# A change to a kernel

A Trainium2 kernel in Tile. Each change is traced through the code before it is run; then its result is given, and at the end why.

## The inputs

From the reference program:

~~~python
kernel_name = 'mk_adj_resnorm_d4_adj_512_45ee3c'
~~~

The reference program's inputs, by name, type and shape:

~~~text
x: float32 [2708, 512]
adj: float32 [2708, 2708]
L0_gnn_W: float32 [512, 512]
L0_gnn_b: float32 [512]
L1_gnn_W: float32 [512, 512]
L1_gnn_b: float32 [512]
L2_gnn_W_stack: float32 [2, 512, 1024]
L3_gnn_W: float32 [8, 512, 64]
L3_gnn_b: float32 [8, 64]
~~~

## The kernel

This version passes the check below. Parts that the changes do not touch are left out, as marked.

~~~python
from contextlib import ExitStack
import concourse.bass as bass
import concourse.tile as tile
from concourse import mybir
from concourse.masks import make_identity
from concourse._compat import with_exitstack
FP = mybir.dt.float32
FR = mybir.dt.float32r
BF = mybir.dt.bfloat16
I32 = mybir.dt.int32
U8 = mybir.dt.uint8
AF = mybir.ActivationFunctionType
ALU = mybir.AluOpType
AX = mybir.AxisListType
PSUM = bass.MemoryType.PSUM
DRAM = bass.MemoryType.DRAM
P = 128
N = 2708
D = 512
NB = 22
NP = NB * P
DC = D // P
BANK = 512
CH = [(0, 512), (512, 512), (1024, 512), (1536, 512), (2048, 384), (2432, 276)]
GROUPS = [(0, 4), (4, 8), (8, 12), (12, 16), (16, 19), (19, 22)]
GW = 256
NG = NP // GW
SW = 452
SCHUNKS = [(c, min(SW, N - c)) for c in range(0, N, SW)]
QUARTERS, QW = 4, P // 4
ONLY, REST = 2, 4
LISTS = QUARTERS * ONLY + REST
PAD = 16
FAR = 4096
PAGES, WIDES = 82, 11
TWO = 3
LISTED = (3, 4, 5)
WORD = 16
ROW = D + sum(-(-CH[k][1] // WORD) for k in LISTED)
LN_EPS = 1e-5
DEG_EPS = 1e-8
SLOPE = 0.01
def word_at(i, q):
    return D + (i * P - CH[LISTED[0]][0] + q * QW) // WORD
def rows_of(i):
    return min(P, N - i * P)
class Ordered:
    def __init__(self, tc):
        self.tc, self.last = tc, {}
        for name in ("tensor", "vector", "scalar", "gpsimd", "sync"):
            setattr(self, name, OrderedEngine(self, getattr(tc.nc, name)))
class OrderedEngine:
    def __init__(self, owner, engine):
        self.owner, self.engine = owner, engine
    def __getattr__(self, name):
        call = getattr(self.engine, name)
        def issue(*args, **kw):
            ins = call(*args, **kw)
            engine, last = ins.ins.engine, self.owner.last
            if engine in last:
                self.owner.tc.add_manual_dep(
                    ins.ins,
                    last[engine],
                    mybir.DependencyInfo(
                        mybir.DependencyClass.NoSync, mybir.DependencyReason.DATA
                    ),
                    reason="order of issue",
                )
            last[engine] = ins.ins.name
            return ins
        return issue
class Kernel:
    def __init__(self, ctx, tc, x_in, x_t, adj, adj_t, w0, b0, w1, b1, w2, w2_t, w3, b3, out):
# ... lines 74 to 79 left out
        const = ctx.enter_context(tc.tile_pool(name="const", bufs=1))
        self.small = ctx.enter_context(tc.tile_pool(name="small", bufs=4))
        scratch = ctx.enter_context(tc.tile_pool(name="scratch", bufs=1, space=DRAM))
        tile_ = lambda name, shape, dt: const.tile(shape, dt, tag=name, name=name)
# ... lines 84 to 100 left out
        self.saved = [
            [scratch.tile([P, D], FP, tag=f"x{s}_{i}", name=f"x{s}_{i}") for i in range(NB)]
            for s in range(2)
        ]
        self.rows3 = scratch.tile([NP, ROW], FP, tag="rows3", name="rows3")
        self.saved.append([self.rows3[i * P : (i + 1) * P, :D] for i in range(NB)])
        self.between = [
            scratch.tile([P, D], FP, tag=f"y_{i}", name=f"y_{i}") for i in range(NB)
        ]
        self.masks = [
            scratch.tile([P, NB, w], U8, tag=f"mask{k}", name=f"mask{k}")
            for k, (_, w) in enumerate(CH)
        ]
        self.turned = [
            [
                scratch.tile([P, DC, w], FP, tag=f"t{s}_{k}", name=f"t{s}_{k}")
                for k, (_, w) in enumerate(CH)
            ]
            for s in range(2)
# ... lines 120 to 166 left out
    def load_w(self, pool, src, width, name, bufs=1):
        w = pool.tile([P, DC, width], FP, tag="w", name=name, bufs=bufs)
        self.nc.gpsimd.dma_start(w, src.rearrange("(c p) f -> p c f", p=P))
        return w
    def rsqrt(self, dst, src, eps, nc=None):
        nc = nc or self.nc
        p, n = dst.shape
        v = self.small.tile([P, 4], FP, tag="rs_v", name="rs_v")[:p, :n]
        y = self.small.tile([P, 4], FP, tag="rs_y", name="rs_y")[:p, :n]
        t = self.small.tile([P, 4], FP, tag="rs_t", name="rs_t")[:p, :n]
# ... lines 177 to 183 left out
    def layernorm(self, dst, r, nc=None):
        nc = nc or self.nc
        p = r.shape[0]
        st = self.small.tile([P, 6], FP, tag="ln_st", name="ln_st")[:p]
        mv = self.small.tile([P, 2], FP, tag="ln_mv", name="ln_mv")[:p]
        rstd = self.small.tile([P, 1], FP, tag="ln_r", name="ln_r")[:p]
        nc.vector.bn_stats(st, r)
        nc.vector.bn_aggr(mv, st)
        self.rsqrt(rstd, mv[:, 1:2], LN_EPS, nc)
        nc.vector.tensor_scalar(dst, r, mv[:, 0:1], rstd, ALU.subtract, ALU.mult)
    def transposed(self, pool, src, name):
        ps = pool.tile([P, DC, P], FP, tag="tr", name=f"tr_{name}")
        for c in range(DC):
            self.nc.tensor.transpose(ps[:, c, :], src[:, bass.ts(c, P)], self.ident)
        return ps
    def times_w(self, pool, src, w, lo, name):
        ps = pool.tile([P, D], FP, tag="mm", name=f"mm_{name}")
        for c in range(DC):
            self.nc.tensor.matmul(
                ps, src[:, c, :], w[:, c, lo : lo + D], start=(c == 0), stop=(c == DC - 1)
            )
        return ps
    def attention(self, before, after):
        nc, tc, small = self.nc, self.tc, self.small
        with ExitStack() as ctx:
            pool = lambda name, bufs, **kw: ctx.enter_context(
                tc.tile_pool(name=name, bufs=bufs, **kw)
# ... lines 211 to 215 left out
            x = [gat.tile([P, D], FP, tag=f"x{i}", name=f"x{i}") for i in range(NB)]
            z = [gat.tile([P, D], FP, tag=f"z{i}", name=f"z{i}") for i in range(NB)]
            for i in range(NB):
                nc.gpsimd.dma_start(x[i], before[i])
            wst = gat.tile([P, DC, N], FP, tag="wst", name="wst")
            smat = [gat.tile([P, NP], FP, tag=f"s{k}", name=f"s{k}") for k in range(2)]
            for s in smat:
                nc.gpsimd.memset(s[:, N:], 0.0)
            def scores(i):
                s = smat[i % 2]
                mx = small.tile([P, len(SCHUNKS)], FP, tag="mx", name=f"mx{i}")
                ps = self.transposed(ps_tr, z[i], f"wh{i}")
                wht = turned.tile([P, DC, P], FP, tag="t", name=f"wht{i}")
                nc.vector.tensor_copy(wht, ps)
                for k, (c0, cw) in enumerate(SCHUNKS):
                    sp = ps_mm.tile([P, D], FP, tag="mm", name=f"sp{i}_{k}")
# ... lines 232 to 249 left out
            def softmax(i, mx):
                s = smat[i % 2]
                nmax = small.tile([P, 1], FP, tag="nmax", name=f"nmax{i}")
                den = small.tile([P, 1], FP, tag="den", name=f"den{i}")
                rden = small.tile([P, 1], FP, tag="rden", name=f"rden{i}")
# ... lines 255 to 257 left out
                for c0, cw in SCHUNKS:
                    a = adjp.tile([P, SW], FP, tag="a", name=f"gat_a{i}_{c0}")
# ... lines 260 to 262 left out
            def weigh(i):
                s = smat[i % 2]
                acc = ps_acc.tile([P, D], FP, tag="acc", name=f"acc2_{i}")
                groups = [list(range(c, min(c + 4, NB))) for c in range(0, NB, 4)]
                def turn_group(k):
                    ps = ps_tr.tile([P, 4, P], FP, tag="tr", name=f"etr{i}_{k}")
                    et = etp.tile([P, 4, P], FP, tag="et", name=f"et{i}_{k}")
                    n = len(groups[k])
                    for q, c in enumerate(groups[k]):
                        nc.tensor.transpose(ps[:, q, :], s[:, bass.ts(c, P)], self.ident)
                    if k % 2:
                        nc.vector.tensor_copy(et[:, :n, :], ps[:, :n, :])
                    else:
                        nc.scalar.copy(et[:, :n, :], ps[:, :n, :])
                    return et
                et = turn_group(0)
                for k, group in enumerate(groups):
                    ahead = turn_group(k + 1) if k + 1 < len(groups) else None
                    for q, c in enumerate(group):
                        nc.tensor.matmul(
                            acc, et[:, q, :], z[c], start=(c == 0), stop=(c == NB - 1)
# ... lines 284 to 286 left out
            def finish(i, acc, rden, last):
                r = rows.tile([P, D], FP, tag="row", name=f"r2_{i}")
                nc.vector.scalar_tensor_tensor(r, acc, rden, x[i], ALU.mult, ALU.add)
                if not last:
                    nc.vector.scalar_tensor_tensor(x[i], r, SLOPE, r, ALU.mult, ALU.max)
                    return
                first = rows.tile([P, D], FP, tag="before", name=f"xb{i}", bufs=2)
                nc.gpsimd.dma_start(first, before[i])
                nc.vector.scalar_tensor_tensor(r, r, SLOPE, r, ALU.mult, ALU.max)
                nc.vector.tensor_add(r, r, first)
                self.layernorm(x[i], r)
                nc.gpsimd.dma_start(after[i], x[i])
            for layer in range(2):
                w = self.load_w(wpool, self.w2[layer], 2 * D, f"w_2{layer}")
                for i in range(NB):
                    ps = self.transposed(ps_tr, x[i], f"x{i}")
                    xt = turned.tile([P, DC, P], FP, tag="t", name=f"xt{i}")
                    nc.scalar.copy(xt, ps)
                    ws = rows.tile([P, D], FP, tag="row", name=f"ws{i}")
# ... lines 306 to 319 left out
    def general(self):
        nc, tc, small = self.nc, self.tc, self.small
        ones, ones_b, rdeg, dis = self.ones[:, 0:1], self.ones_b[:, 0:1], self.rdeg, self.dis
        def layer(number, source, weights, scale, bias, epilogue):
            with ExitStack() as ctx:
                pool = lambda name, bufs, **kw: ctx.enter_context(
                    tc.tile_pool(name=name, bufs=bufs, **kw)
# ... lines 327 to 332 left out
                bt = zp.tile([P, D], FP, tag="bias", name=f"g_b{number}")
                nc.gpsimd.dma_start(bt, bias.partition_broadcast(P))
                x = [zp.tile([P, D], FP, tag=f"x{i}", name=f"g_x{i}") for i in range(NB)]
                z = [zp.tile([P, D], FP, tag=f"z{i}", name=f"g_z{i}") for i in range(NB)]
                for i in range(NB):
                    nc.gpsimd.dma_start(x[i], source[i])
                for i in range(NB):
                    xt = turned.tile([P, DC, P], FP, tag="t", name=f"g_xt{i}")
                    nc.scalar.copy(xt, self.transposed(ps_tr, x[i], f"g_x{i}"))
                    ps = self.times_w(ps_mm, xt, w, 0, f"g_z{i}")
                    if scale is None:
                        nc.scalar.copy(z[i], ps)
                    else:
                        nc.scalar.activation(z[i], ps, AF.Copy, scale=scale[:, i : i + 1])
                def count(g, at):
                    some = ap.tile([P, NB, GW], BF, tag="some", name=f"some{g}", bufs=1)
                    part = ap.tile([P, GW], FP, tag="part", name=f"part{g}")
# ... lines 350 to 353 left out
                    def rest():
                        for j in range(GW // P):
                            i = g * (GW // P) + j
                            ps = ps_mm.tile([P, 2], FP, tag="mm", name=f"deg{i}")
                            for c in range(NB):
                                nc.tensor.matmul(
                                    ps[:, 0:1],
                                    some[:, c, bass.ts(j, P)],
                                    ones_b,
                                    start=(c == 0),
                                    stop=(c == NB - 1),
                                )
                            nc.tensor.matmul(
                                ps[:, 1:2], part[:, bass.ts(j, P)], ones, start=True, stop=True
                            )
                            deg = small.tile([P, 2], FP, tag="deg", name=f"deg_sb{i}")
                            nc.vector.tensor_copy(deg, ps)
                            nc.vector.tensor_scalar_max(deg[:, 0:1], deg[:, 0:1], 1.0)
                            nc.vector.reciprocal(rdeg[:, i : i + 1], deg[:, 0:1])
                            self.rsqrt(dis[:, i : i + 1], deg[:, 1:2], DEG_EPS)
                    return rest
                for g in range(NG):
                    at = ap.tile([P, NB, GW], FP, tag="at", name=f"g_at{number}_{g}")
# ... lines 377 to 381 left out
                    for j in range(GW // P):
                        i = g * (GW // P) + j
                        acc = ps_acc.tile([P, D], FP, tag="acc", name=f"g_acc{number}_{i}")
# ... lines 385 to 394 left out
                        r = rows.tile([P, D], FP, tag="row", name=f"g_r{number}_{i}")
                        o = rows.tile([P, D], FP, tag="o", name=f"g_o{number}_{i}")
                        epilogue(i, acc, bt, x[i], z[i], r, o)
        def end0(i, acc, bt, x, z, r, o):
            nc.vector.tensor_add(r, acc, z)
            nc.vector.scalar_tensor_tensor(r, r, rdeg[:, i : i + 1], z, ALU.mult, ALU.add)
            nc.vector.tensor_add(r, r, bt)
            nc.vector.scalar_tensor_tensor(r, r, 0.0, x, ALU.max, ALU.add)
            self.layernorm(o, r)
            nc.gpsimd.dma_start(self.saved[0][i], o)
        def end1(i, acc, bt, x, z, r, o):
            nc.vector.scalar_tensor_tensor(r, acc, dis[:, i : i + 1], bt, ALU.mult, ALU.add)
            nc.vector.tensor_add(r, r, x)
            self.layernorm(o, r)
            nc.gpsimd.dma_start(self.saved[1][i], o)
        def end3(i, acc, bt, x, z, r, o):
            nc.vector.tensor_add(r, acc, bt)
            nc.vector.tensor_add(r, r, x)
            self.layernorm(o, r)
            n = rows_of(i)
            nc.gpsimd.dma_start(self.out[i * P : i * P + n, :], o[:n, :])
# ... lines 416 to 420 left out
    def other_weights(self):
        nc = self.nc
        with self.tc.tile_pool(name="ps_bad", bufs=1, space=PSUM) as ps_bad:
            total = self.small.tile([P, 1], FP, tag="bad_sum", name="bad_sum")
            nc.vector.tensor_reduce(total, self.bad, AX.X, ALU.add)
            ps = ps_bad.tile([P, 1], FP, tag="bad", name="bad_ps")
            nc.tensor.matmul(ps, self.ones, total, start=True, stop=True)
            flag = self.small.tile([P, 1], I32, tag="flag", name="flag")
            nc.vector.tensor_scalar_min(flag, ps, 1.0)
        return nc.values_load(flag[0:1, 0:1])
def blocks_of(k):
    c0, cw = CH[k]
    return [(c0 // P + q, q * P, min(P, cw - q * P)) for q in range(-(-cw // P))]
def lists_of(i):
    if rows_of(i) <= QW:
        return [[QUARTERS * ONLY]] + [[t] for t in range(ONLY)]
    rest = [[QUARTERS * ONLY + t] for t in range(REST)]
    return rest + [[q * ONLY + t for q in range(QUARTERS)] for t in range(ONLY)]
def cost(columns):
    return 4 * columns / 2400
class Layer:
    def __init__(self, number, source, weights, bias):
        self.number, self.source, self.weights, self.bias = number, source, weights, bias
        self.hi, self.lo = [None] * NB, [None] * NB
        self.rows = [None] * NB
        self.acc, self.ht, self.done, self.part = {}, {}, {}, {}
        self.begun = {}
        self.loaded = set()
class Run:
    def __init__(self, *layers):
        self.layers, self.before, self.phase = layers, None, 0
        self.seq = [
            (ly, k, g) for ly in layers for k in range(len(CH)) for g in range(len(GROUPS))
        ]
class Fast:
    def __init__(self, kernel):
        self.k, self.tc = kernel, kernel.tc
        self.nc = Ordered(kernel.tc)
    def page(self, name, dtype=FP, shape=(P, BANK)):
        return self.pages.tile(list(shape), dtype, tag="page", name=name)
    def wide(self, name, shape=(P, D + P)):
        return self.wides.tile(list(shape), FP, tag="wide", name=name)
    def bank(self, half, name, shape=(P, BANK)):
        return self.banks[half % 2].tile(list(shape), FP, tag="bank", name=name)
    def run(self):
        kernel, nc = self.k, self.nc
        with ExitStack() as ctx:
            pool = lambda name, bufs, **kw: ctx.enter_context(
                self.tc.tile_pool(name=name, bufs=bufs, reuse_waits="tile", **kw)
            )
            self.pages, self.wides = pool("pages", PAGES), pool("wides", WIDES)
            self.small, self.lists = pool("small_f", 4), pool("lists", 1)
            self.banks = [pool(f"banks{h}", 4, space=PSUM) for h in range(2)]
            given = [kernel.x_in[bass.ts(i, P), :] for i in range(NB)]
            l0 = Layer(0, given, kernel.w0, kernel.b0)
            l1 = Layer(1, kernel.saved[0], kernel.w1, kernel.b1)
            l3 = Layer(3, kernel.saved[2], kernel.w3, kernel.b3)
            self.attention = attention = Attention(self)
            self.jobs, self.due, self.other, self.beats = [], None, 1, 0
            run = Run(l0, l1)
            for t in range(len(run.seq)):
                self.step(run, t)
            attention.project(attention.layers[0], 0)
            for g in range(3):
                self.ends(run, g)
                if g == 1:
                    attention.project(attention.layers[0], 1)
            run = Run(l3)
            run.seq = [(l3, k, g) for k in range(TWO) for g in range(4)]
            run.seq += [(l3, k, g) for k in range(TWO) for g in (4, 5)]
            attention.run(self.early(run))
            for j in range(*GROUPS[5]):
                l3.rows[j] = attention.made[j]
            listed = Listed(self, l3)
            listed.run(self.rest(run, listed))
    def work(self, engine):
        while self.jobs:
            job = self.jobs[0][1]
            if self.due is None:
                self.due = next(job)
            if self.due != engine:
                return
            self.due = next(job, None)
            if self.due is not None:
                return
            self.jobs.pop(0)
    def beat(self):
        self.beats += 1
        if self.beats % 3 != 1:
            self.work(("DVE", "", "PE")[self.beats % 3])
    def packed(self, k):
        while self.jobs and self.jobs[0][0] <= k:
            self.work("PE")
            self.work("DVE")
    def early(self, run):
        seq = run.seq
        yield True
        self.load(*seq[0])
        self.load(*seq[1])
        yield True
        self.prepare(*seq[0])
        yield True
        for t in range(4 * TWO):
            ly, k, g = seq[t]
            if t < 2:
                self.attention.need(GROUPS[t + 2][1] - 1)
            self.load(*seq[t + 2])
            if t == 4:
                self.load_weights(ly)
            if t == 4 * TWO - 1:
                self.attention.need(GROUPS[4][1] - 1)
                for j in range(*GROUPS[4]):
                    ly.rows[j] = self.attention.made[j]
            self.prepare(*seq[t + 1])
            if g == 3:
                ly.begun[k] = []
            for n, j in enumerate(range(*GROUPS[g])):
                if t == 0:
                    self.multiply(ly, k, g, [j])
                else:
                    self.multiply(ly, k, g, ds=[n])
                self.attention.advance(2 * cost(CH[k][1]))
                if g == 3:
                    b = self.page(f"begun{k}_{n}")
                    self.nc.scalar.copy(b[:, : CH[k][1]], ly.acc[k][n][:, : CH[k][1]])
                    ly.begun[k].append(b)
                yield True
    def rest(self, run, listed):
        for t in range(4 * TWO, len(run.seq)):
            ly, k, g = run.seq[t]
            self.before_products(run, t)
            if g == 4:
                self.residual(ly, k)
            for d in range(DC):
                self.multiply(ly, k, g, ds=[d])
                listed.advance(3 * 2 * 0.226)
                if d % 2:
                    yield True
            if g == 4:
                continue
            self.biased(ly, k)
            self.evict(ly, k)
            yield True
            for i, n, ps in self.project_blocks(ly, k):
                listed.advance(DC * cost(D))
                listed.later(2.0, lambda a=(i, n, ps): listed.end(*a))
                yield True
    def layernorm(self, rows, scalar=False):
        nc, small = self.nc, self.small
        m = len(rows)
        mv = small.tile([P, DC, 2], FP, tag="mv", name="mv")
        if any(n < P for _, _, n in rows):
            nc.vector.memset(mv, 1.0)
        for q, (r, _, n) in enumerate(rows):
            st = small.tile([P, 6], FP, tag="st", name="st")
            nc.vector.bn_stats(st[:n], r[:n])
            nc.vector.bn_aggr(mv[:n, q, :], st[:n])
        y = small.tile([P, DC], FP, tag="y", name="y")[:, :m]
        self.rsqrt(y, mv[:, :m, 1], LN_EPS)
        if scalar:
            shift = small.tile([P, DC], FP, tag="ln_shift", name="ln_shift")[:, :m]
            nc.vector.scalar_tensor_tensor(shift, mv[:, :m, 0], -1.0, y, ALU.mult, ALU.mult)
            for q, (r, o, n) in enumerate(rows):
                nc.scalar.activation(
                    o[:n],
# ... lines 586 to 590 left out
            return
        for q, (r, o, n) in enumerate(rows):
            nc.vector.tensor_scalar(
                o[:n], r[:n], mv[:n, q, 0:1], y[:n, q : q + 1], ALU.subtract, ALU.mult
            )
    def few(self, half, name, n, columns, weights, moving):
        ps = self.bank(half, name)
        for c in range(DC):
            self.nc.tensor.matmul(
                ps[c * QW : c * QW + n, :columns], weights(c), moving(c), start=True, stop=True
            )
        return ps
    def total(self, dst, ps, n, columns):
        part = lambda c: ps[c * QW : c * QW + n, :columns]
        self.nc.vector.tensor_copy(dst, part(0))
        for c in range(1, DC):
            self.nc.vector.tensor_add(dst, dst, part(c))
    def rsqrt(self, dst, src, eps):
        nc, small = self.nc, self.small
        p, n = dst.shape
        y = small.tile([P, DC], FP, tag="rs_y", name="rs_y")[:p, :n]
        t = small.tile([P, DC], FP, tag="rs_t", name="rs_t")[:p, :n]
        v = small.tile([P, DC], FP, tag="rs_v", name="rs_v")[:p, :n]
# ... lines 614 to 620 left out
    def turn(self, rows, k, half, name, dst, queue):
        nc, cw = self.nc, CH[k][1]
        for c in range(DC):
            ps = self.bank(half, f"tr_{name}_{c}")
            for q, (r, n) in enumerate(rows):
                nc.tensor.transpose(
                    ps[:, q * P : q * P + n], r[:n, bass.ts(c, P)], self.k.ident[:n, :n]
                )
            t = self.page(f"{name}_{c}")
            nc.scalar.copy(t[:, :cw], ps[:, :cw])
            queue.dma_start(dst[:, c, :], t[:, :cw])
    def load_weights(self, ly):
        nc = self.nc
        ly.w = []
        for c in range(DC):
            w = self.page(f"w{ly.number}_{c}")
            nc.gpsimd.dma_start(w, ly.weights[bass.ts(c, P), :])
            ly.w.append(w)
        ly.bt = self.page(f"bias{ly.number}")
        nc.gpsimd.dma_start(ly.bt, ly.bias.partition_broadcast(P))
    def load_rows(self, ly, j):
        if ly.rows[j] is None:
            ly.rows[j] = self.page(f"x{ly.number}_{j}")
            queue = self.nc.sync if ly.number == 3 else self.nc.gpsimd
            queue.dma_start(ly.rows[j], ly.source[j])
    def halve(self, ly, j):
        nc = self.nc
        hi = self.page(f"xh{ly.number}_{j}", FR)
        lo = self.page(f"xl{ly.number}_{j}", FR)
        s = self.k.dis[:, j : j + 1] if ly.number == 1 else 1.0
        x = ly.rows[j]
        if j == NB - 1:
            x, s = self.fold(ly, x, s)
            hi, lo = hi[:, :P], lo[:, :P]
        nc.scalar.activation(hi, x, AF.Copy, scale=s)
        nc.vector.scalar_tensor_tensor(lo, x, s, hi.bitcast(FP), ALU.mult, ALU.subtract)
        ly.hi[j], ly.lo[j], ly.rows[j] = hi, lo, None
    def fold(self, ly, x, s):
        nc = self.nc
        f = self.page(f"fold{ly.number}")[:, :P]
        for d in range(DC):
            nc.scalar.copy(f[d * QW : (d + 1) * QW], x[:QW, bass.ts(d, P)])
        if ly.number == 1:
            t = self.small.tile([P, 1], FP, tag="dis_f", name="dis_f")
            for d in range(DC):
                nc.vector.tensor_copy(t[d * QW : (d + 1) * QW], s[:QW])
            s = t
        return f, s
    def load(self, ly, k, g):
# ... lines 670 to 672 left out
        ly.loaded.add((k, g))
        js = range(*GROUPS[g])
        if ly.number == 0:
            tiles = []
            for j in js:
                at = self.wide(f"at{ly.number}_{k}_{j}")
                tiles.append(at)
                if j < NB - 1:
                    self.nc.sync.dma_start(
# ... lines 682 to 695 left out
        if k == 0 and ly.number == 0:
            for j in range(*GROUPS[g]):
                self.load_rows(ly, j)
        if k == 0 and ly.number == 3 and g < 4:
            for j in range(*GROUPS[g]):
                self.load_rows(ly, j)
        if ly.number == 0 and g == 2:
# ... lines 703 to 706 left out
    def prepare(self, ly, k, g):
        nc, (c0, cw) = self.nc, CH[k]
        ats = ly.done.pop(("at", k, g), None)
        if ats is None:
            return
        ms = []
        for j, at in zip(range(*GROUPS[g]), ats):
            if k == 0:
                self.halve(ly, j)
            m = self.page(f"m{ly.number}_{k}_{j}", FR)
            nc.scalar.copy(m[:, :cw], at[:, :cw])
            ms.append(m)
        ly.done["m", k, g] = ms
        if ly.number == 0:
            self.examine(ly, k, g, ats)
        if ly.number == 1:
            at, (j0, j1) = ly.done.pop(("bytes", k, g)), GROUPS[g]
            feeds = self.k.feeds.rearrange("p i q j -> p j (i q)")
            i0, full = c0 // QW, cw // QW
            sets = [(j0, j1, P)] if j1 < NB else [(j0, j1 - 1, P), (j1 - 1, j1, QW)]
            if k in LISTED:
                self.words(k, ms, sets, feeds)
                return
            for q0, q1, n in ((0, full, QW), (full, -(-cw // QW), cw % QW)):
                for a, b, rows in sets if q0 < q1 else ():
                    v = at[:rows, a - j0 : b - j0, q0 * QW : q0 * QW + (q1 - q0) * n]
                    nc.vector.tensor_reduce(
                        feeds[:rows, a:b, i0 + q0 : i0 + q1],
                        v.rearrange("p j (q i) -> p j q i", i=n),
                        AX.X,
                        ALU.max,
                    )
# ... lines 739 to 777 left out
    def examine(self, ly, k, g, ats):
        nc, cw = self.nc, CH[k][1]
        b0 = GROUPS[g][0]
        if g == 0:
            ly.part[k] = self.page(f"part{k}", BF, (P, 2, BANK))
# ... lines 783 to 799 left out
                )
            nc.gpsimd.tensor_copy(at_b[:, q : q + m, :cw], some[:, :m, :cw])
            n = QW if b0 + q == NB - 1 else P
            p, t = ly.part[k][:n, :m, :cw], some[:n, :m, :cw]
            if b0 + q == 0:
                nc.vector.tensor_copy(p, t)
            else:
                nc.vector.tensor_add(p, p, t)
        nc.gpsimd.dma_start(
            self.k.masks[k][:, b0 : b0 + len(ats), :], at_b[:, : len(ats), :cw]
        )
    def multiply(self, ly, k, g, only=None, ds=range(DC)):
        nc, cw = self.nc, CH[k][1]
        blocks = only or range(*GROUPS[g])
        two = ly.number == 3 and k < TWO
        starts, stops = ((0, 16), (15, NB - 2)) if two else ((0,), (NB - 2,))
        if blocks[0] in starts and 0 in ds:
            half = 0 if two else k
            ly.acc[k] = [self.bank(half, f"acc{ly.number}_{k}_{d}") for d in range(DC)]
        ms = ly.done["m", k, g]
        if blocks[-1] == NB - 1:
            blocks = blocks[:-1]
            for x in (ly.hi, ly.lo) if 0 in ds else ():
                for d in range(DC):
                    few = slice(d * QW, (d + 1) * QW)
                    nc.tensor.matmul(
                        ly.acc[k][d][:, :cw],
                        x[NB - 1][few],
                        ms[-1][few, :cw],
                        start=False,
                        stop=False,
                    )
        todo = [(d, j) for d in ds for j in blocks]
        if k == 0 and g + 1 < len(GROUPS):
            todo.sort(key=lambda a: a[1])
        for d, j in todo:
            for x, first in ((ly.hi, True), (ly.lo, False)):
                nc.tensor.matmul(
                    ly.acc[k][d][:, :cw],
                    x[j][:, bass.ts(d, P)],
                    ms[j - GROUPS[g][0]][:, :cw],
                    start=(j in starts and first),
                    stop=(j in stops and not first),
                )
    def degrees(self, ly, k, g):
        nc, cw = self.nc, CH[k][1]
        i0, n = CH[k][0] // P, len(blocks_of(k))
        if g == len(GROUPS) - 2:
            ly.both = both = self.page(f"both{k}", BF)
            if cw % P:
# ... lines 850 to 866 left out
        cnt = self.small.tile([P, DC], FP, tag="cnt", name=f"cnt_sb{k}")[:, :n]
# ... lines 868 to 874 left out
    def evict(self, ly, k):
        nc, cw = self.nc, CH[k][1]
        ly.ht[k] = ht = []
        xt = ly.done.pop(("xt", k), None)
        for d in range(DC):
            t = self.page(f"ht{ly.number}_{k}_{d}")
            if xt:
                nc.vector.tensor_add(t[:, :cw], ly.acc[k][d][:, :cw], xt[d][:, :cw])
            elif k in ly.begun:
                nc.vector.tensor_add(t[:, :cw], ly.acc[k][d][:, :cw], ly.begun[k][d][:, :cw])
            elif d % 2:
                nc.vector.tensor_copy(t[:, :cw], ly.acc[k][d][:, :cw])
            else:
                nc.scalar.copy(t[:, :cw], ly.acc[k][d][:, :cw])
            ht.append(t)
        del ly.acc[k]
    def project(self, ly, k):
        return list(self.project_blocks(ly, k))
    def project_blocks(self, ly, k):
        half = 0 if ly.number == 3 else k
        for i, lo, n in blocks_of(k):
            yield i, n, self.times_w(ly, half, i, n, lambda c: ly.ht[k][c][:, lo : lo + n])
    def times_w(self, ly, half, i, n, columns):
        nc, name = self.nc, f"mm{ly.number}_{i}"
        if n <= QW:
            return self.few(half, name, n, D, columns, lambda c: ly.w[c])
        ps = self.bank(half, name)
        for c in range(DC):
            nc.tensor.matmul(ps[:n], columns(c), ly.w[c], start=(c == 0), stop=(c == DC - 1))
        return ps
    def residual(self, ly, k):
        for i, _, _ in blocks_of(k):
            self.residual_of(ly, i)
    def residual_of(self, ly, i):
        t = self.page(f"xres{ly.number}_{i}")
        (self.nc.sync if ly.number == 3 else self.nc.gpsimd).dma_start(t, ly.source[i])
        ly.done["xres", i] = t
    def biased(self, ly, k):
        for i, _, n in blocks_of(k):
            x = ly.done["xres", i]
            self.nc.vector.tensor_add(x[:n], x[:n], ly.bt[:n])
    def combine(self, ly, i, n, ps):
# ... lines 917 to 935 left out
        return x
    def finish(self, ly, k, parts, scalar=False):
        nc, out = self.nc, []
        for i, n, x in parts:
            o = self.page(f"o{ly.number}_{i}")
            if n < P and ly.number == 0:
                nc.vector.memset(o, 0.0)
            out.append((i, o, n))
        self.layernorm([(x, o, n) for (_, n, x), (_, o, _) in zip(parts, out)], scalar)
        for i, o, n in out:
# ... lines 946 to 951 left out
    def before_products(self, run, t):
        seq = run.seq
        ly, k, g = seq[t]
        if t == 0:
            mixing = self.attention.mix(0)
            next(mixing)
            self.load(*seq[0])
            self.load(*seq[1])
            self.k.constants(self.page)
            self.prepare(*seq[0])
        if t + 2 < len(seq):
            self.load(*seq[t + 2])
        if t == 1 and ly.number == 0:
            self.load_weights(ly)
        if ly.number == 0 and k == len(CH) - 1:
            if g < 4:
                for j in range(*GROUPS[g]):
                    self.load_rows(run.layers[1], j)
        if ly.number == 1 and k == 0 and g == 0:
            for j in range(*GROUPS[4]):
                self.load_rows(ly, j)
        if t + 1 < len(seq):
            self.prepare(*seq[t + 1])
        if ly.number == 0 and g == len(GROUPS) - 2:
            self.degrees(ly, k, g)
        if t == 0:
            for _ in mixing:
                pass
    def step(self, run, t):
        ly, k, g = run.seq[t]
        self.other = (k + 1) % 2
        self.before_products(run, t)
        if ly.number == 0 and (k, g) == (1, 0):
            self.attention.blank()
        if ly.number == 1 and k == len(CH) - 1 and g in (2, 3, 4):
            self.attention.begin(g - 2)
        self.multiply(ly, k, g)
        wide = CH[k][1] == BANK
        if run.before and run.phase in ((1, 3, 4, 5) if wide else (1, 5)):
            self.work("PE")
        if run.before:
            self.ends(run, run.phase)
            run.phase += 1
            if run.phase in ((3, 4, 5) if wide else (4,)):
                self.work("DVE")
        if g == (4 if ly.number == 3 and k < TWO else 3):
            self.residual(ly, k)
            if k == len(CH) - 1 and ly is not run.layers[-1]:
                self.load_weights(run.layers[1])
        if g == len(GROUPS) - 1:
            if ly.number == 3:
                self.biased(ly, k)
# ... lines 1004 to 1010 left out
            if ly.number == 1:
                self.jobs.append((k, self.index(k)))
                self.work("DVE")
    def ends(self, run, g):
        nc, (ly, k) = self.nc, run.before
# ... lines 1016 to 1029 left out
    def index(self, k):
        nc, kernel = self.nc, self.k
        i0, n, nq = CH[k][0] // P, len(blocks_of(k)), QUARTERS
        tile_ = lambda tag, shape, dt: self.lists.tile(shape, dt, tag=tag, name=f"{tag}{k}")
        one, four = [P, n, NB], [P, n, nq, NB]
        flat = lambda t: t.rearrange("p n q j -> p (n q) j")
        def running(f):
            m = f.shape[1]
            for e in range(5):
                to = ups[1 + e % 2][:, :m, :]
                nc.vector.tensor_add(
                    to[:, :, PAD:], f[:, :, PAD:], f[:, :, PAD - 2**e : PAD + NB - 2**e]
                )
                f = to
            return f
        def ranks(name, f, up):
            ps = self.bank(self.other, f"{name}{k}", [P, f.shape[1], NB])
            nc.tensor.matmul(ps, kernel.ones_b, up[:, :, PAD:], start=True, stop=False)
            nc.tensor.matmul(ps, kernel.since, f[:, :, PAD:], start=False, stop=True)
            return ps
        def over_quarters(to, a, b, f):
            nc.vector.tensor_add(a, f[:, :, 0, :], f[:, :, 1, :])
            nc.vector.tensor_add(b, f[:, :, 2, :], f[:, :, 3, :])
            nc.vector.tensor_add(to, a, b)
# ... lines 1054 to 1100 left out
        nc.vector.tensor_reduce(top, place_r, AX.X, ALU.max)
        for q, (i, _, _) in enumerate(blocks_of(k)):
            room = sum(t >= nq * ONLY for ts in lists_of(i) for t in ts) * P
            nc.vector.tensor_scalar(
# ... lines 1105 to 1138 left out
    def one_hot(self, s, row, which):
        nc, kernel = self.nc, self.k
        rows = []
        for j0 in range(0, NB, 8):
# ... lines 1143 to 1149 left out
            )
            rows.append(at_row)
        tile_ = lambda tag, w: self.lists.tile([P, NB, w], BF, tag=tag, name=f"{tag}{s}", bufs=2)
        hit, both = tile_("hit", LISTS), tile_("both", 2 * LISTS)
# ... lines 1154 to 1164 left out
class Chunk:
    def __init__(self, ly, k):
        self.ly, self.k, self.cw = ly, k, CH[k][1]
        self.name = f"{ly.number}_{k}"
        self.blocks = blocks_of(k)
        self.s, self.masks, self.ends = {}, {}, []
        self.softened = 0
        self.fetched, self.rden = [], None
        self.x, self.first = {}, {}
        self.to_weigh = []
        for q, (i, _, _) in enumerate(self.blocks):
            ts = lists_of(i)
            self.to_weigh += [(q, t, t is ts[0], t is ts[-1]) for t in ts]
        self.to_fetch = [(q, t) for q, ts, _, _ in self.to_weigh for t in ts]
        self.first_fetch = self.to_fetch[0]
class AttentionLayer:
    def __init__(self, number, pairs):
        self.number, self.pairs = number, pairs
        self.w, self.mixed, self.xt, self.wst = [], [], {}, {}
class Attention:
    AHEAD = WIDES - 1
    def __init__(self, fast):
# ... lines 1187 to 1189 left out
        self.scratch = self.k.ctx.enter_context(
            tc.tile_pool(name="pairs", bufs=1, space=DRAM)
        )
        self.pairs = [
            [
                self.scratch.tile([2, NP, D + 2 * P], FP, tag=f"p{a}{b}", name=f"pairs{a}{b}")
# ... lines 1196 to 1199 left out
        self.mixed = self.scratch.tile([DC, P, D], FP, tag="mixed", name="mixed")
        self.layers = [AttentionLayer(a, self.pairs[a]) for a in range(2)]
        self.clock, self.fetch_free, self.pending = 0.0, 0.0, []
    def blank(self):
        blank = [self.page(f"blank{e}") for e in range(2)]
        self.k.bits(self.page)
        for e, t in enumerate(blank):
            self.nc.gpsimd.memset(t, 0.0)
            for pairs in (p for ly in self.pairs for p in ly):
                for r in range(2):
                    c = e * D
                    w = min(D, D + 2 * P - c)
                    self.nc.sync.dma_start(pairs[r, N:, c : c + w], t[: NP - N, :w])
        m = P - QW
        self.nc.sync.dma_start(self.k.rows3[NP - m :, D:], blank[0][:m, : ROW - D])
    def begin(self, step):
        if step == 0:
            self.load_w(self.layers[0])
        else:
            self.load_xt(self.layers[0], step - 1)
            if step == 2:
                self.load_xt(self.layers[0], 2)
    def mix(self, a):
# ... lines 1223 to 1236 left out
        for m in range(DC):
# ... lines 1238 to 1241 left out
            else:
                self.layers[a].mixed.append(t)
    def load_w(self, ly):
        for c in range(DC):
            t = self.page(f"w2_{ly.number}_{c}")
            self.nc.sync.dma_start(t, self.k.w2[ly.number, bass.ts(c, P), :D])
            ly.w.append(t)
            if ly.number == 0:
                t = self.page(f"mixed_{c}")
                self.nc.sync.dma_start(t, self.mixed[c])
                ly.mixed.append(t)
    def load_xt(self, ly, k):
        if k >= len(CH) or k in ly.xt:
            return
        ly.xt[k] = xt = []
        for c in range(DC):
            t = self.page(f"xt2_{ly.number}_{k}_{c}")
            self.nc.sync.dma_start(
                t[:, : CH[k][1]], self.k.turned[ly.number][k][:, c, :]
            )
            xt.append(t)
    def project(self, ly, k):
        for _ in self.project_steps(ly, k):
            self.f.beat()
    def project_steps(self, ly, k):
        nc, a, cw = self.nc, ly.number, CH[k][1]
        xt = ly.xt[k]
        ly.wst[k] = []
        for m in range(DC):
# ... lines 1271 to 1280 left out
            nc.scalar.copy(t[:, :cw], ps[:, :cw])
            ly.wst[k].append(t)
            self.advance(DC * cost(cw))
            yield True
# ... lines 1285 to 1310 left out
    def load_moving(self, ch):
        ch.xt = []
        for c in range(DC):
            t = self.page(f"xs{ch.name}_{c}")
            self.nc.sync.dma_start(
                t[:, : ch.cw], self.k.turned[ch.ly.number][ch.k][:, c, :]
            )
            ch.xt.append(t)
    def scores(self, ch, j):
        nc, n, cw = self.nc, rows_of(j), ch.cw
# ... lines 1321 to 1343 left out
    def greatest(self, ch, j):
        n, cw, s = rows_of(j), ch.cw, ch.s[j]
        if j == 1:
            ch.top = self.page(f"top{ch.name}")
            self.nc.vector.tensor_max(ch.top[:, :cw], ch.s[0][:, :cw], s[:, :cw])
        elif j > 1:
            self.nc.vector.tensor_max(ch.top[:n, :cw], ch.top[:n, :cw], s[:n, :cw])
    def shift_rows(self, ch):
        nc = self.nc
        ps = self.bank(1, f"tr_top{ch.name}", (P, DC, P))
        for q, (_, lo, n) in enumerate(ch.blocks):
            nc.tensor.transpose(ps[:n, q, :], ch.top[:, lo : lo + n], self.k.ident)
        mx = self.f.small.tile([P, DC], FP, tag="mx", name=f"mx{ch.name}")
# ... lines 1357 to 1363 left out
    def parts(self, ch):
        full = ch.cw // P
        return [p for p in ((0, full, P), (full, len(ch.blocks), ch.cw % P)) if p[0] < p[1]]
    def shift_columns(self, ch):
        nc = self.nc
        ps = self.bank(1, f"tr_mx{ch.name}")
        for q, (_, lo, n) in enumerate(ch.blocks):
            nc.tensor.transpose(ps[:, lo : lo + n], ch.wide[:n, q, :], self.k.ident[:n, :n])
        ch.shift = self.page(f"shift{ch.name}")
        nc.scalar.copy(ch.shift[:, : ch.cw], ps[:, : ch.cw])
    def load_masks(self, ch):
        for j0, j1 in GROUPS:
            a = self.page(f"a{ch.name}_{j0}", U8, (P, DC, BANK))
            self.nc.sync.dma_start(
                a[:, : j1 - j0, : ch.cw], self.k.masks[ch.k][:, j0:j1, :]
            )
            for j in range(j0, j1):
                ch.masks[j] = a[:, j - j0, :]
# ... lines 1382 to 1418 left out
    def divisor(self, ch):
# ... lines 1420 to 1429 left out
        ch.rden = self.f.small.tile([P, DC], FP, tag="rden", name=f"rden{ch.name}")
# ... lines 1431 to 1455 left out
    def fetch_ahead(self):
        count = sum(len(c.fetched) for c in self.chunks)
        for c in self.chunks:
            while c.to_fetch:
                if c.softened <= NB or count >= self.AHEAD:
                    return
                self.fetch(c)
                count += 1
    def advance(self, us):
        self.clock += us
        while self.pending and self.pending[0][0] <= self.clock:
            self.pending.pop(0)[1]()
    def later(self, us, what):
        self.pending.append((self.clock + us, what))
        self.pending.sort(key=lambda a: a[0])
    def weigh(self, wait=False):
        nc = self.nc
        self.fetch_ahead()
# ... lines 1474 to 1476 left out
        q, ts, first, last = ch.to_weigh[0]
# ... lines 1478 to 1531 left out
    def run(self, next_layer):
        f = self.f
        f.other = 1
        chunks = [[Chunk(ly, k) for k in range(len(CH))] for ly in self.layers]
        for k in range(2, len(CH)):
            self.load_xt(self.layers[0], k)
            self.load_xt(self.layers[0], k + 1)
            if k == len(CH) - 1:
                self.load_moving(chunks[0][0])
            for _ in self.project_steps(self.layers[0], k):
                f.beat()
        for ly in self.layers:
            fill = self.second(chunks[1][0]) if ly.number == 0 else next_layer
            self.layer(ly, chunks[ly.number], fill)
# ... lines 1546 to 1580 left out
        last = chunks[-1]
# ... lines 1582 to 1600 left out
    def need(self, i):
        while i not in self.made:
            if not self.weigh(True):
                self.pending.pop(0)[1]()
    def until(self, clock, fill):
        while self.clock < clock:
            if not self.weigh() and not next(fill, False):
                return
    def second(self, first):
        ly = self.layers[1]
# ... lines 1611 to 1626 left out
class Listed:
    AHEAD = WIDES - 1
    def __init__(self, fast, ly):
        self.f, self.k, self.nc, self.ly = fast, fast.k, fast.nc, ly
        blocks = [b for k in LISTED for b in blocks_of(k)]
        self.to_weigh = []
        for i, _, n in [blocks[-1], *blocks[:-1]]:
            ts = lists_of(i)
            self.to_weigh += [(i, n, t, t is ts[0], t is ts[-1]) for t in ts]
        self.to_fetch = [(i, t) for i, _, ts, _, _ in self.to_weigh for t in ts]
        self.fetched, self.pending = [], []
        self.clock, self.free = 0.0, 3.0
        self.done = []
    def advance(self, us):
        self.clock += us
        while self.pending and self.pending[0][0] <= self.clock:
            self.pending.pop(0)[1]()
    def later(self, us, what):
        self.pending.append((self.clock + us, what))
        self.pending.sort(key=lambda a: a[0])
    def fetch_ahead(self):
        while self.to_fetch and len(self.fetched) < self.AHEAD:
            i, t = self.to_fetch.pop(0)
            g = self.f.wide(f"g3_{i}_{t}")
            self.nc.gpsimd.indirect_dma_start(
                out=g[:, :ROW],
                out_offset=None,
                in_=self.k.rows3,
                in_offset=bass.IndirectOffsetOnAxis(ap=self.k.givers[:, i, t : t + 1], axis=0),
            )
            self.free = max(self.free, self.clock) + 1.25
            self.fetched.append((g, self.free + 5))
    def weigh(self, wait=False):
# ... lines 1660 to 1663 left out
        i, n, ts, first, last = self.to_weigh[0]
# ... lines 1665 to 1677 left out
        tile_ = lambda tag, dt: f.lists.tile(
# ... lines 1679 to 1709 left out
        def turn():
            ps = f.bank(1, f"tr3_{i}", (P, DC, P))
            for c in range(DC):
                nc.tensor.transpose(
                    ps[:, c, :n], r[:n, bass.ts(c, P)], self.k.ident[:n, :n]
                )
            t = f.page(f"turned3_{i}", FP, (P, DC, P))
            nc.scalar.copy(t[:, :, :n], ps[:, :, :n])
            self.advance(0.45)
            self.later(1.2, lambda: self.project(i, n, t))
        self.later(1.2, turn)
    def project(self, i, n, t):
        f, x = self.f, self.ly.done["xres", i]
        ps = f.times_w(self.ly, 1, i, n, lambda c: t[:, c, :n])
        self.nc.vector.tensor_add(x[:n], x[:n], self.ly.bt[:n])
        self.advance((1 if n <= QW else DC) * cost(D))
        self.later(2.0, lambda: self.end(i, n, ps))
    def end(self, i, n, ps):
        f = self.f
        self.done.append((i, n, f.combine(self.ly, i, n, ps)))
        if len(self.done) > 1 or not self.to_weigh:
            f.finish(self.ly, None, self.done, True)
            self.done = []
    def run(self, products):
        while True:
            if self.weigh() or next(products, False):
                continue
            if self.pending:
                self.advance(self.pending[0][0] - self.clock)
            elif not self.weigh(True):
                return
# ... lines 1741 to 1764 left out
):
# ... lines 1766 to 1786 left out
    for name, a in given.items():
        a = np.ascontiguousarray(a)
        arrays[f"in_{name}"] = a
        args.append(
            nc.dram_tensor(
# ... lines 1792 to 1794 left out
    args.append(nc.dram_tensor("out", (N, D), FP, kind="ExternalOutput").ap())
# ... lines 1796 to 1800 left out
~~~

## The check

Each version is built for the chip and then run in the instruction-level simulator with its race detector on. The run must end, and the outputs must be finite and agree with the reference within bounds. A version can fail by a data race, a semaphore race, a deadlock, NaN or inf, wrong values, a read of memory that it has not written, or a refusal by the build. The simulator fills memory that was never written with NaN and refuses most reads of bytes that still belong to an earlier tile. Tile gives a tile its slot at its first write; tiles of one tag take their slots in the order in which the code first writes them, while other ready work may be reordered; a deadlock over slots is found when the kernel is built.

## Change 1, to the kernel above

~~~diff
--- before.py
+++ after.py
@@ -487,7 +487,9 @@
                     attention.project(attention.layers[0], 1)
             run = Run(l3)
             run.seq = [(l3, k, g) for k in range(TWO) for g in range(4)]
-            run.seq += [(l3, k, g) for k in range(TWO) for g in (4, 5)]
+            run.seq.append((l3, TWO - 1, 4))
+            run.early = len(run.seq)
+            run.seq += [(l3, k, g) for k in range(TWO) for g in (4, 5) if g == 5 or k < TWO - 1]
             attention.run(self.early(run))
             for j in range(*GROUPS[5]):
                 l3.rows[j] = attention.made[j]
@@ -520,7 +522,7 @@
         yield True
         self.prepare(*seq[0])
         yield True
-        for t in range(4 * TWO):
+        for t in range(run.early):
             ly, k, g = seq[t]
             if t < 2:
                 self.attention.need(GROUPS[t + 2][1] - 1)
@@ -532,25 +534,24 @@
                 for j in range(*GROUPS[4]):
                     ly.rows[j] = self.attention.made[j]
             self.prepare(*seq[t + 1])
-            if g == 3:
+            last = g == (4 if k == TWO - 1 else 3)
+            if last:
                 ly.begun[k] = []
-            for n, j in enumerate(range(*GROUPS[g])):
+            for n in range(DC):
                 if t == 0:
-                    self.multiply(ly, k, g, [j])
+                    self.multiply(ly, k, g, [n])
                 else:
                     self.multiply(ly, k, g, ds=[n])
                 self.attention.advance(2 * cost(CH[k][1]))
-                if g == 3:
+                if last:
                     b = self.page(f"begun{k}_{n}")
                     self.nc.scalar.copy(b[:, : CH[k][1]], ly.acc[k][n][:, : CH[k][1]])
                     ly.begun[k].append(b)
                 yield True
     def rest(self, run, listed):
-        for t in range(4 * TWO, len(run.seq)):
+        for t in range(run.early, len(run.seq)):
             ly, k, g = run.seq[t]
             self.before_products(run, t)
-            if g == 4:
-                self.residual(ly, k)
             for d in range(DC):
                 self.multiply(ly, k, g, ds=[d])
                 listed.advance(3 * 2 * 0.226)
@@ -558,6 +559,7 @@
                     yield True
             if g == 4:
                 continue
+            self.residual(ly, k)
             self.biased(ly, k)
             self.evict(ly, k)
             yield True
@@ -812,7 +814,8 @@
         nc, cw = self.nc, CH[k][1]
         blocks = only or range(*GROUPS[g])
         two = ly.number == 3 and k < TWO
-        starts, stops = ((0, 16), (15, NB - 2)) if two else ((0,), (NB - 2,))
+        b = GROUPS[4 if k == TWO - 1 else 3][1]
+        starts, stops = ((0, b), (b - 1, NB - 2)) if two else ((0,), (NB - 2,))
         if blocks[0] in starts and 0 in ds:
             half = 0 if two else k
             ly.acc[k] = [self.bank(half, f"acc{ly.number}_{k}_{d}") for d in range(DC)]
~~~

### Trace

1. The hunks in diff order.
   - `run`: layer 3's sequence gets `(l3, TWO - 1, 4)` after the first twelve steps, `run.early` holds that length, and the tail drops the entry.
   - `early`: the loop bound becomes `run.early`.
   - `early` body: `last` replaces `g == 3`, `range(DC)` replaces the range over the group, and `begun` pages are written at `last`.
   - `rest`: it starts at `run.early`. `residual` moves from `g == 4` to after the g = 5 products.
   - `multiply`: the constants 16 and 15 become `b` and `b - 1`, which depend on k. This touches start and stop flags and the allocation of `acc` banks in half 0.

2. The sequence by hand. TWO = 3, so indices 0 to 11 are k = 0, 1, 2 with g = 0..3, and index 12 is (2,4). `run.early` = 13. The tail is 13 (0,4), 14 (0,5), 15 (1,4), 16 (1,5), 17 (2,5), for a length of 18. In `early` the largest index read is `seq[t + 2]` at t = 12, which is `seq[14]`. The attribute is set before `attention.run(self.early(run))`. All indices exist.

3. Does step (2,4) use `ly.hi[16..18]` before they exist? `if k == 0: self.halve(ly, j)` is reached only by preparing (0,4). At t = 11 the rows come from `ly.rows[j] = self.attention.made[j]`, and `prepare(seq[12])` is (2,4), which halves nothing. At t = 12, `self.prepare(*seq[t + 1])` is (0,4): it halves rows 16, 17 and 18 from those entries, and the line stands before the products. `hi` and `lo` are therefore written ahead of the (2,4) matmuls.

4. Rows 19 to 21: (0,5) is prepared in `rest` at t = 13, through `before_products`. By then `l3.rows[j] = attention.made[j]` over `GROUPS[5]` has run, since `listed.run` comes after it. The load of (0,5) at t = 12 asks for no rows, because the layer 3 branch says `g < 4`. The middle of `load` is left out, but the printed part shows nothing missing for this order.

5. The inner loop. For t = 0, `[n]` gives blocks 0, 1, 2, 3, the same as `GROUPS[0]`. For g = 4 the group has three blocks but `range(DC)` runs d = 0..3, as the four accumulators need. `last` is g = 3 for k = 0 and 1, and g = 4 for k = 2. Each chunk thus writes four `begun` pages once, after its partial sum.

6. Flags for the early part. For k = 0, `b = GROUPS[3][1]` = 16, so starts are (0, 16) and stops (15, 20), the former values. For k = 2, `b = GROUPS[4][1]` = 19, so starts are (0, 19) and stops (18, 20). Step (2,0) allocates four banks with block 0 and starts at j = 0. Steps (2,1) to (2,3) add. Step (2,4) adds blocks 16 to 18, and its last `lo` matmul at j = 18 has stop. The copy to `begun` follows. The first partial sum, blocks 0 to 18, is complete.

7. The tail for k = 0. At (0,4), `blocks[0]` = 16 is in starts, so new banks are taken and j = 16 `hi` starts. At (0,5), `blocks[-1] == NB - 1`, so the folded block 21 is issued first with `start=False`, onto sums that (0,4) has already opened. Blocks 19 and 20 follow without start. This is a sound group. k = 1 goes the same way.

8. The tail for k = 2 has only (2,5), called with ds = [0], [1], [2], [3]. At ds = [0], `blocks` is 19, 20, 21 and `blocks[0]` = 19 is in starts, so four new banks named `acc3_2_0` to `acc3_2_3` are taken. Which instruction writes them first? Before `todo`, the branch `if blocks[-1] == NB - 1:` shortens blocks to 19, 20 and issues, for `hi` and `lo` and all four d, a matmul of block 21 with `start=False`. That is eight matmuls, two in each fresh bank. Nothing has opened a group there.

9. Next, `todo` is (0,19), (0,20). The first matmul has `start=(j in starts and first)`, true for j = 19 with `hi`, into `ly.acc[2][0][:, :512]`. The Trainium skill's PSUM page says that a first matmul clears the written bits of the bank and overwrites, and that a later one adds. So the sum of block 21 in bank 0 is replaced by the j = 19 product. The calls ds = [1], [2], [3] do the same to banks 1, 2 and 3. The fold is not issued again, because it is guarded by `if 0 in ds`.

10. Could the order on the engine save it? `Ordered` adds a dependency from each instruction to the previous one on its engine, and the skill's TensorE page says matmuls start and complete in program order. The fold always lands first and the start always wipes it, on any schedule.

11. Does block 21 come back elsewhere? `evict` for k = 2 adds `ly.acc[k][d]` to `ly.begun[k][d]`. `begun` holds blocks 0 to 18 and acc holds only 19 and 20. Source rows 2688 to 2707, twenty of them, are missing from the aggregate of columns 1024 to 1535. `finish` normalises and writes those rows of the output with the loss in them.

12. What do the `start=False` matmuls see at step 8? They may add to sums of an earlier tile of the bank where the bits are set. That matters only if the simulator counts accumulation as a refused read. The bytes are afterwards overwritten across all 512 columns, so stale content or NaN does not survive.

13. The moved `residual`. At g = 5, `self.residual(ly, k)` issues the DMA into `xres` pages, then `biased` reads `ly.done["xres", i]`. The page is written before it is read, and Tile orders the add after the DMA. For k = 2 no g = 4 visit remains in `rest`, so the new place is the only one, and it runs.

14. Page slots. At t = 12 the pages held include the 38 `hi` and `lo` for 19 blocks, three `m` for (2,4), three for (0,4), eight to twelve `begun`, and five for weights and bias. This is close to the former end of `early`. Pages of the attention are partly left out, so the total cannot be formed. Nothing printed shows a cycle.

15. Weighing. The lost fold of block 21 for chunk 2 is certain and finite, and affects 512 output rows wherever an edge comes from the last twenty nodes. A refusal of the accumulating write as a read of another tile's bytes is possible but less supported. The forecast is that the run ends and the comparison with the reference fails.

Verdict before the run: it gives wrong values (chance of passing: 4 in 100).

### Result

The version read memory that it had not written, or went out of bounds.

~~~text
RuntimeError: Attempt to read data for psum tensor acc3_2_0_17280 (id: 676) accessed memory that's potentially conflicting with
  - mm3_4_16985 (line 464, id: 667)
~~~

## Trying a fix

Step 8 found the fault, and step 12 raised this refusal. `acc3_2_0` (suffix 17280, id 676) is the fresh bank that the fold's `start=False` matmul accumulates into; the bytes still belong to `mm3_4_16985`, whose line names line 464 and id 667. The fold must open each group.

~~~diff
--- before.py
+++ after.py
@@ -823,5 +823,5 @@
         if blocks[-1] == NB - 1:
             blocks = blocks[:-1]
-            for x in (ly.hi, ly.lo) if 0 in ds else ():
+            for x, first in ((ly.hi, True), (ly.lo, False)) if 0 in ds else ():
                 for d in range(DC):
                     few = slice(d * QW, (d + 1) * QW)
@@ -830,7 +830,8 @@
                         x[NB - 1][few],
                         ms[-1][few, :cw],
-                        start=False,
+                        start=(blocks[0] in starts and first),
                         stop=False,
                     )
+            starts = ()
         todo = [(d, j) for d in ds for j in blocks]
         if k == 0 and g + 1 < len(GROUPS):
~~~

For (2,5) the `hi` fold now starts all four banks, and the empty `starts` keeps block 19 from wiping them in any of the four calls. Elsewhere group 5 begins outside `starts`, so its flags stay. Instructions, their order and slot use are those of the version that already reached the simulator, so a new slot deadlock is unlikely. What remains is a later fault that the refusal hid, perhaps around the moved `residual`. Chance of passing: 88 in 100.

The patched version passed the check.

The run confirms that opening chunk 2's second group with the fold passes the check; the patched version was not run on a chip. The patch cures the fault: it alters start flags only, adds no order and keeps the whole change. The flag on the fold and `starts = ()` were tested only together. By the flag rules, the first alone would end this refusal, and on a chip block 19 would still erase the fold.

## Why change 1 failed

By the PSUM page of the Trainium skill, a matmul without the first flag adds where the written bit is set, and the projection's matmuls had left the bits of these banks set. Before the change starts were (0, 16), and (k,4) opened the banks before (k,5) issued the fold.

A chip would be harmed too (not run): by the same rule the start at j = 19 overwrites block 21's sum, giving wrong values silently.

The trace in hindsight. Steps 8 to 10 found the faulty order, and step 11 its numerical result. Step 12 stopped short: "That matters only if the simulator counts accumulation as a refused read" was left as an open condition, and step 15 called the refusal "possible but less supported". Step 15's forecast that "the run ends and the comparison with the reference fails" was false: the run stopped before any comparison. The previous owner of the bank was never traced.

The printed code showed it: `half = 0 if ly.number == 3 else k` sends the projection of chunk 1, blocks 4 to 7, through half 0, which has four banks, and `times_w` writes all 512 columns of each. The fold must then add to another tile's bytes, and the stated check refuses a read of such bytes. That stop comes at the first fold matmul, before any output is compared, so it outranks the wrong values. The lost sum is real but masked. The patched version has neither fault.

To carry over. When a change moves where an accumulation group opens, find the first matmul issued into each fresh bank, including special-case blocks ahead of the main loop, and check that it carries start and that no later matmul of the group starts the same bank again. If the first does not carry start, name the bank's previous tile and ask whether its written bits are set: in this check, adding to bytes that still belong to that tile is a refused read before any wrong value is compared.
